# Criss-cross attention: piece-major layouts for the attention value inputs, reordered last trip of the column-energy work on three engines, and an earlier load into the buffer that shares space with Sy

A Trainium2 kernel in raw Bass, reviewed for correctness before it was run.

## The reference

~~~python
import numpy as np
import jax
import jax.numpy as jnp
def _softmax(x, axis=-1):
    return jax.nn.softmax(x, axis=axis)
def _gelu(x):
    return jax.nn.gelu(x, approximate=True)
def _silu(x):
    return jax.nn.silu(x)
def _sigmoid(x):
    return jax.nn.sigmoid(x)
def _layernorm(x, axis=-1, eps=1e-5):
    m = jnp.mean(x, axis=axis, keepdims=True)
    v = jnp.var(x, axis=axis, keepdims=True)
    return (x - m) / jnp.sqrt(v + eps)
def _scatter_add(tgt, idx, src, axis=0):
    return tgt.at[idx].add(src)
def _segment_sum(src, seg, n):
    return jax.ops.segment_sum(src, seg, n)
kernel_name = 'mk_conv_seq_d1_conv_nhwc96_fe286c'
def setup_inputs(seed: int = 0):
    np.random.seed(seed)
    _w = jnp.asarray
    def _rec_inputs():
        import jax
        import jax.numpy as jnp
        _gk = jax.random.key(seed)
        x = -9.26e-05 + 0.9999 * jax.random.normal(jax.random.fold_in(_gk, 1), (8, 512, 96, 96), jnp.float32)
        return x
    x = _rec_inputs()
    def _L0_conv_setup():
        import jax, jax.numpy as jnp
        import numpy as np
        B, C, H, W = (8, 512, 96, 96)
        CQ = C // 8
        NEG = jnp.float32(1e+30)
        ks = jax.random.split(jax.random.key(seed), 8)
        s = 0.05
        return {'x': jax.random.normal(ks[0], (B, C, H, W), jnp.float32), 'Wq': jax.random.normal(ks[1], (CQ, C), jnp.float32) * s, 'bq': jnp.zeros((CQ,), jnp.float32), 'Wk': jax.random.normal(ks[2], (CQ, C), jnp.float32) * s, 'bk': jnp.zeros((CQ,), jnp.float32), 'Wv': jax.random.normal(ks[3], (C, C), jnp.float32) * s, 'bv': jnp.zeros((C,), jnp.float32), 'gamma': jnp.full((1,), 0.1, jnp.float32)}
    _L0_conv_all = _L0_conv_setup()
    _L0_conv_in = {k: v for k, v in _L0_conv_all.items() if k in ('Wq', 'bq', 'Wk', 'bk', 'Wv', 'bv', 'gamma', )}
    del _L0_conv_all
    return {
        "x": x,
        "L0_conv_Wq": _L0_conv_in["Wq"],
        "L0_conv_bq": _L0_conv_in["bq"],
        "L0_conv_Wk": _L0_conv_in["Wk"],
        "L0_conv_bk": _L0_conv_in["bk"],
        "L0_conv_Wv": _L0_conv_in["Wv"],
        "L0_conv_bv": _L0_conv_in["bv"],
        "L0_conv_gamma": _L0_conv_in["gamma"],
    }
def reference(x, L0_conv_Wq, L0_conv_bq, L0_conv_Wk, L0_conv_bk, L0_conv_Wv, L0_conv_bv, L0_conv_gamma):
    import jax
    import jax.numpy as jnp
    def _L0_conv_ref(x, Wq, bq, Wk, bk, Wv, bv, gamma):
        import jax, jax.numpy as jnp
        import numpy as np
        B, C, H, W = (8, 512, 96, 96)
        CQ = C // 8
        NEG = jnp.float32(1e+30)
        q = jnp.einsum('oc,bchw->bohw', Wq, x) + bq[None, :, None, None]
        k = jnp.einsum('oc,bchw->bohw', Wk, x) + bk[None, :, None, None]
        v = jnp.einsum('oc,bchw->bohw', Wv, x) + bv[None, :, None, None]
        energy_H = jnp.einsum('bchw,bcgw->bhwg', q, k)
        eye = jnp.eye(H, dtype=x.dtype)
        energy_H = energy_H - NEG * eye[None, :, None, :]
        energy_W = jnp.einsum('bchw,bchv->bhwv', q, k)
        att = jax.nn.softmax(jnp.concatenate([energy_H, energy_W], axis=-1), axis=-1)
        att_H, att_W = (att[..., :H], att[..., H:])
        out_H = jnp.einsum('bcgw,bhwg->bchw', v, att_H)
        out_W = jnp.einsum('bchv,bhwv->bchw', v, att_W)
        return gamma * (out_H + out_W) + x
    def _gn(v, G=32, eps=1e-5):
        B_, H_, W_, C_ = v.shape
        g = v.reshape(B_, H_, W_, G, C_ // G)
        m = jnp.mean(g, axis=(1, 2, 4), keepdims=True)
        s = jnp.var(g, axis=(1, 2, 4), keepdims=True)
        return ((g - m) / jnp.sqrt(s + eps)).reshape(v.shape)
    def _ln_c(v, eps=1e-6):
        m = jnp.mean(v, axis=-1, keepdims=True)
        s = jnp.var(v, axis=-1, keepdims=True)
        return (v - m) / jnp.sqrt(s + eps)
    def _ln_t(v, eps=1e-5):
        m = jnp.mean(v, axis=-1, keepdims=True)
        s = jnp.var(v, axis=-1, keepdims=True)
        return (v - m) / jnp.sqrt(s + eps)
    def _to_tokens(v):
        B_, H_, W_, C_ = v.shape
        return v.reshape(B_, H_ * W_, C_)
    def _from_tokens(t, like):
        return t.reshape(like.shape)
    x = _L0_conv_ref(x, L0_conv_Wq, L0_conv_bq, L0_conv_Wk, L0_conv_bk, L0_conv_Wv, L0_conv_bv, L0_conv_gamma)
    return x
_drawn_inputs = setup_inputs
def setup_inputs(seed=0):
    import zlib
    import numpy as np
    out = dict(_drawn_inputs(seed))
    spreads = {'L0_conv_bq': (0.0, 0.321), 'L0_conv_bk': (0.0, 0.8), 'L0_conv_bv': (0.0, 0.8)}
    factors = {}
    for name, (base, spread) in spreads.items():
        noise = np.random.default_rng([zlib.crc32(name.encode()), seed]).standard_normal(out[name].shape)
        drawn = base * np.exp(spread * noise) if base else spread * noise
        out[name] = jnp.asarray(drawn.astype(out[name].dtype))
    for name, factor in factors.items():
        out[name] = (out[name] * factor).astype(out[name].dtype)
    return out
~~~

## The kernel before

This version passed the check below.

Parts that the change does not touch are left out, as marked.

~~~python
from contextlib import ExitStack
import concourse.bass as bass
from concourse import mybir
ALU = mybir.AluOpType
ACT = mybir.ActivationFunctionType
AX_X = mybir.AxisListType.X
AX_XY = mybir.AxisListType.XY
F32 = mybir.dt.float32
F32R = mybir.dt.float32r
P = 128
N = 96
POS = N * N
ROWS = 4
CP = ROWS * N
CHUNKS = N // ROWS
ERING = 4
PRING = 3
PRING_C = 4
PIECE = 2
PIECES = N // PIECE
CRING = 6
RRING = 3
CBANKS = 4
RBANKS = 4
BLOCK = 32
BLOCKS = N // BLOCK
COPIES = P // BLOCK
A_FIRST, A_LAST = 6, 17
B_FIRST, B_LAST = 18, 22
B_EACH = 5
# ... lines 31 to 37 left out
def criss_cross_attention(nc, x, x_col, x_row, wqk_t, wv_t, bqk, bv, gamma, out):
    B = x.shape[0]
    C = wv_t.shape[0]
    CT = C // P
    CQ = wqk_t.shape[1] // 2
    assert x.shape[1] == CHUNKS and x.shape[2] == P and x.shape[3] == CT * CP and 2 * CQ == P
    HALVES = 2
    halves = [slice(h * CT // HALVES, (h + 1) * CT // HALVES) for h in range(HALVES)]
    SLOT = CT * CP
    e_dram = nc.dram_tensor("e_scratch", (2, B, CHUNKS, BLOCKS, N, ROWS * BLOCK), F32, kind="Internal").ap()
    ctx = ExitStack()
    with ctx:
        def sb(name, shape, dt=F32, at=None):
            return (at or ctx).enter_context(nc.sbuf_tensor(name, shape, dt))
        def sem(name):
            return ctx.enter_context(nc.semaphore(name))
        with ExitStack() as s1:
            XA = sb("XA", [P, 2, CT, CP], F32, s1)
            Sx = sb("Sx", [P, 2, CT, CP], F32R, s1)
            E = sb("E", [P, ERING, CP], F32, s1)
            KQ = sb("KQ", [P, POS], F32, s1)
# ... lines 59 to 68 left out
        Y = sb("Y", [P, CHUNKS + 1, CT, CP])
        SX_SLOTS, E_SLOT, KQ_SLOT, KG_SLOT = (2, 3), 4, 5, 11
# ... lines 71 to 80 left out
        Q = sb("Q", [P, 2, CP])
# ... lines 82 to 84 left out
        F = sb("F", [P, 2, BLOCKS, N])
# ... lines 86 to 89 left out
        bank = [ctx.enter_context(nc.psum_tensor(f"bank{i}", [P, 512], F32)) for i in range(8)]
# ... lines 91 to 109 left out
        def weights(i):
# ... lines 111 to 113 left out
            return Pe[:, j, :] if j < PRING else Q[:, 0, :]
        def keys(i):
            return slice(0, N) if p_buffer(i) % 2 else slice(BLOCK, P)
        def no_keys(i):
            return slice(N, P) if p_buffer(i) % 2 else slice(0, BLOCK)
        def by_row(at):
            return at.rearrange("p (b r f) -> p r b f", b=BLOCKS, r=ROWS)
        def by_block(at):
            return at.rearrange("p (b r f) -> p b r f", b=BLOCKS, r=ROWS)
        def per_block(at):
            return at.rearrange("k (p q) -> k q p", q=BLOCKS).unsqueeze(2).to_broadcast((N, BLOCKS, COPIES, BLOCK))
        def column_piece(i):
            j = i % CRING
            return XT_r[:, j, :, :] if j < RRING else XT_c[:, j - RRING, :, :]
# ... lines 128 to 157 left out
        START = {**{s: 16 for s in by_dma}, **{s: 8 for s in (*by_pe, *by_act, *by_dve, *by_pool)}}
# ... lines 159 to 181 left out
        def load_p(eng, b, i):
# ... lines 183 to 188 left out
            e_landed(eng, b, n if along else CHUNKS + n)
            eng.dma_start(weights(i)[keys(i), :], e_dram[along, b, n, :, :, :].rearrange("b (p q) x -> (b p) (q x)", q=BLOCKS))\
                .then_inc(p_in[p_buffer(i)], 16)
        def batches(eng, prologue, whole, last):
            prologue()
            for b in range(B - 1):
                whole(b)
            last(B - 1)
        block = ctx.enter_context(nc.Block())
        @block.sync
        def _(sp):
            for s in by_dma:
                sp.sem_inc(s, START[s])
            def load_xa(a, m):
                if m >= 2:
                    sp.wait_ge(x_lo_made, past(x_lo_made, (a * CHUNKS + m - 1) * HALVES))
                else:
                    out_landed(sp, a - 1, m)
                sp.dma_start(XA[:, m % 2, :, :].rearrange("p t n -> p (t n)"), x[a, m, :, :]).then_inc(xa_in[m % 2], 16)
            def load_xa_first(m):
                if m >= 4:
                    sp.wait_ge(x_lo_made, past(x_lo_made, (m - 3) * HALVES))
                    sp.wait_ge(qk_summed, past(qk_summed, m - 3))
                sp.dma_start(xa(0, m).rearrange("p t n -> p (t n)"), x[0, m, :, :]).then_inc(xa_first_in[m % 4], 16)
            def store_row_energies(a, m):
                sp.wait_ge(e_exped, past(e_exped, e_no(a, m)))
                sp.dma_start(e_dram[1, a, m, :, :, :].rearrange("b i x -> i b x"),
                             E[0:N, m % ERING, :].rearrange("p (b x) -> p b x", b=BLOCKS))\
                    .then_inc(e_stored[m % ERING], 16)
            def store_column_energies(a, g):
                sp.wait_ge(c_masked, past(c_masked, a * CHUNKS + g + 1))
                sp.dma_start(e_dram[0, a, g, :, :, :].rearrange("b i x -> i b x"),
                             E[0:N, g % ERING, :].rearrange("p (b x) -> p b x", b=BLOCKS))\
                    .then_inc(e_stored[g % ERING], 16)
            def load_xtc(b, i):
                if i < RRING:
                    sp.wait_ge(o_summed, past(o_summed, o_no(b, -1)))
                elif i < CRING:
                    sp.wait_ge(proj_summed, past(proj_summed, b * (CHUNKS * CT)))
                else:
                    sp.wait_ge(o_summed, past(o_summed, o_no(b, (i - CRING) * PIECE + PIECE - 1)))
                sp.dma_start(column_piece(i)[keys(i * PIECE // ROWS), :, :], x_col[b, :, i * PIECE:(i + 1) * PIECE, :])\
                    .then_inc(xtc_in[i % CRING], 16)
            def load_xtr(b, i):
                if i < RRING:
                    sp.wait_ge(o_summed, past(o_summed, o_no(b, (PIECES - CRING + i) * PIECE + PIECE - 1)))
                else:
                    sp.wait_ge(o_summed, past(o_summed, o_no(b, N + (i - RRING) * PIECE + PIECE - 1)))
                sp.dma_start(XT_r[keys(CHUNKS + i * PIECE // ROWS), i % RRING, :, :], x_row[b, :, i * PIECE:(i + 1) * PIECE, :])\
                    .then_inc(xtr_in[i % RRING], 16)
            def load_xres(b, n):
                if n in (0, CHUNKS - 1):
                    sp.wait_ge(x_lo_made, past(x_lo_made, min(b + (1 if n == 0 else 2), B) * CHUNKS * HALVES))
                    out_landed(sp, b - 1 if n == 0 else b, CHUNKS - 1 if n == 0 else 0)
                else:
                    sp.wait_ge(y_lo_made, past(y_lo_made, (b * CHUNKS + n) * HALVES))
                sp.dma_start(Y[:, out_slot(n), :, :].rearrange("p t n -> p (t n)"), x[b, n, :, :])\
                    .then_inc(xres_in[n % 2], 16)
            def store_out(b, n):
                sp.wait_ge(out_made, past(out_made, (b * CHUNKS + n + 1) * CT))
                sp.dma_start(out[b, n, :, :], Y[:, out_slot(n), :, :].rearrange("p t n -> p (t n)"))\
                    .then_inc(out_stored[n % 2], 16)
            def store_last(b, c):
                n = CHUNKS - 1
                sp.wait_ge(out_made, past(out_made, (b * CHUNKS + n) * CT + c + 1))
                sp.dma_start(out[b, n, :, c * CP:(c + 1) * CP], Y[:, out_slot(n), c, :]).then_inc(last_stored, 16)
            def first_loads(b):
                if b:
                    for i in range(RRING):
                        load_xtc(b, i)
                for i in range(PRING):
                    load_p(sp, b, i)
            def column_stage(b):
                load_xtc(b, RRING)
                if b:
                    store_last(b - 1, CT - 1)
                load_p(sp, b, PRING_C)
                for i in range(RRING + 1, CRING):
                    load_xtc(b, i)
                for g in range(CHUNKS):
                    for i in (2 * g + CRING, 2 * g + CRING + 1):
                        if i < PIECES:
                            load_xtc(b, i)
                        elif i < PIECES + RRING:
                            load_xtr(b, i - PIECES)
            def row_stage(b, more):
                load_xtr(b, 3)
# ... lines 276 to 279 left out
                for n in range(CHUNKS):
                    a_now = a_chunks(n) if more else []
                    b_now = b_groups(n) if more else []
                    if n + 1 < CHUNKS:
                        load_xres(b, n + 1)
                    elif more:
                        load_p(sp, b + 1, PRING)
                    if more and n + 2 == A_FIRST:
                        load_xa(b + 1, 0)
                        load_xa(b + 1, 1)
                    if a_now and a_now[0]:
                        store_row_energies(b + 1, a_now[0] - 1)
                    if a_now and a_now[0] + 2 < CHUNKS:
                        load_xa(b + 1, a_now[0] + 2)
                    if 2 * n + 6 < PIECES:
                        load_xtr(b, 2 * n + 6)
                    if n + 5 < CHUNKS:
                        load_p(sp, b, CHUNKS + n + 5)
                    if more and n == CHUNKS - 2:
                        first_loads(b + 1)
                    if a_now:
# ... lines 301 to 340 left out
            def whole(b):
                column_stage(b)
                row_stage(b, True)
            def last(b):
                column_stage(b)
                row_stage(b, False)
# ... lines 347 to 350 left out
        def _(pool):
# ... lines 352 to 373 left out
            def scale(b, i):
# ... lines 375 to 379 left out
                at = by_block(weights(i))
                nc.gpsimd.tensor_tensor(at, at, f, ALU.mult).then_inc(p_scaled, 1)
            def zero_xt(b):
                pool.wait_ge(proj_summed, past(proj_summed, b * (CHUNKS * CT)))
                pool.wait_ge(p_scaled, past(p_scaled, p_no(b, PRING - 1)))
                for k, i in enumerate(range(RRING, CRING)):
                    zeroed = b * (CRING - RRING) + k + 1
                    nc.gpsimd.memset(column_piece(i)[no_keys(i * PIECE // ROWS), :, :], 0.0).then_inc(xt_zeroed, 1)
                    pool.wait_ge(xt_zeroed, zeroed)
            def column_stage(b):
# ... lines 390 to 419 left out
            def prologue():
# ... lines 421 to 428 left out
                pool.wait_ge(zeros_made, 2)
                nc.gpsimd.memset(XT_r[:, :, :, :], 0.0).then_inc(zeros_made, 1)
                pool.wait_ge(zeros_made, 3)
                zero_kg(0, before=False)
# ... lines 433 to 438 left out
            def whole(b):
                column_stage(b)
                row_stage(b, True)
            def last(b):
                column_stage(b)
                row_stage(b, False)
            batches(pool, prologue, whole, last)
        @block.scalar
        def _(act):
# ... lines 448 to 472 left out
            def exponentials(a, i):
                act.wait_ge(e_shifted, past(e_shifted, e_no(a, i)))
                at = E[0:N, i % ERING, :]
                nc.scalar.activation(at, at, ACT.Exp).then_inc(e_exped, 1)
            def gather_q(a, g):
                if g == 0:
# ... lines 479 to 488 left out
            def round_y(b, n):
                act.wait_ge(r_added, past(r_added, b * N + (n + 1) * ROWS))
                if n == 0:
                    act.wait_ge(o_summed, past(o_summed, o_no(b, N - 1)))
                for h, cts in enumerate(halves):
                    if h == 0:
                        act.wait_ge(y_half_used, past(y_half_used, b * CHUNKS + n))
                    else:
                        act.wait_ge(proj_summed, past(proj_summed, (b * CHUNKS + n) * CT))
                    nc.scalar.activation(Sy[:, 0, cts, :], Y[:, n + 1, cts, :], ACT.Copy).then_inc(y_hi_made, 1)
            def choose_factors(a):
                act.wait_ge(e_summed, past(e_summed, e_no(a, 2 * CHUNKS - 1)))
# ... lines 501 to 505 left out
            def column_stage(b):
                for j in range(2):
                    out_landed(act, b - 1, CHUNKS - 3 + j)
                act.wait_ge(y_lo_made, past(y_lo_made, b * CHUNKS * HALVES))
                for i in range(ERING):
                    e_landed(act, b, 2 * CHUNKS - ERING + i)
                act.wait_ge(f_made, past(f_made, b * 2 + 2))
                for g in range(CHUNKS):
                    move_column(b, g * ROWS + 1)
                    move_column(b, g * ROWS + 3)
                    if g + PRING_C + 1 < CHUNKS + PRING:
                        load_p(act, b, g + PRING_C + 1)
                    elif g == CHUNKS - 1:
                        load_p(act, b, CHUNKS + PRING)
            def row_stage(b, more):
                round_y(b, 0)
                for n in range(CHUNKS):
                    a_now = a_chunks(n) if more else []
                    b_now = b_groups(n) if more else []
                    if a_now:
                        evict_kq(b + 1, a_now[0])
                        round_x(b + 1, a_now[1])
                        exponentials(b + 1, a_now[0])
                        evict_kq(b + 1, a_now[1])
                    if more and n + 1 == A_FIRST:
                        round_x(b + 1, 0)
                    if a_now and a_now[1] + 1 < CHUNKS:
                        round_x(b + 1, a_now[1] + 1)
                    if b_now and b_now[0] == 0:
                        gather_q(b + 1, 0)
                        gather_q(b + 1, 1)
                    for g in b_now[:3]:
                        if g + 2 < CHUNKS:
                            gather_q(b + 1, g + 2)
                        exponentials(b + 1, CHUNKS + g)
                    if n + 1 < CHUNKS:
                        round_y(b, n + 1)
                    if a_now:
                        exponentials(b + 1, a_now[1])
                    for g in b_now[3:]:
                        if g + 2 < CHUNKS:
                            gather_q(b + 1, g + 2)
                        exponentials(b + 1, CHUNKS + g)
                if more:
                    choose_factors(b + 1)
                    factors(b + 1)
            def prologue():
                act.wait_ge(wqk_in, 16)
                nc.scalar.activation(Wqk_hi[:, :, :], raw_qk[:, :, :], ACT.Copy).then_inc(w_hi_made, 1)
                round_x(0, 0)
                round_x(0, 1)
                act.wait_ge(small_in, 48)
                for m in range(CHUNKS):
                    evict_kq(0, m, before=False)
                    if m + 2 < CHUNKS:
                        round_x(0, m + 2)
                    if m:
                        exponentials(0, m - 1)
                exponentials(0, CHUNKS - 1)
                gather_q(0, 0)
                gather_q(0, 1)
# ... lines 567 to 573 left out
            def whole(b):
                column_stage(b)
                row_stage(b, True)
            def last(b):
                column_stage(b)
                row_stage(b, False)
            batches(act, prologue, whole, last)
        @block.vector
        def _(dve):
            for s in by_dve:
                dve.sem_inc(s, START[s])
            def low_x(a, m):
                for h, cts in enumerate(split_halves(a)):
                    dve.wait_ge(x_hi_made, past(x_hi_made, (a * CHUNKS + m) * HALVES + h + 1))
                    nc.vector.tensor_tensor(sx(a, m)[:, 1, cts, :], xa(a, m)[:, cts, :],
                                            sx(a, m)[:, 0, cts, :].bitcast(F32), ALU.subtract).then_inc(x_lo_made, 1)
            def low_y(b, n, h):
                dve.wait_ge(y_hi_made, past(y_hi_made, (b * CHUNKS + n) * HALVES + h + 1))
                nc.vector.tensor_tensor(Sy[:, 1, halves[h], :], Y[:, n + 1, halves[h], :],
                                        Sy[:, 0, halves[h], :].bitcast(F32), ALU.subtract).then_inc(y_lo_made, 1)
            def shift(a, i, before=True):
                along, n = 1 - i // CHUNKS, i % CHUNKS
                src = er_ps(a, n) if along else ec_ps[n % 2]
                ps = src[0:N, 0:CP].rearrange("p (r n) -> p r n", r=ROWS)
                m = mx(along)[:, n * ROWS:(n + 1) * ROWS]
                dve.wait_ge(e_summed, past(e_summed, e_no(a, i)))
                if i == CHUNKS and before:
                    out_landed(dve, a - 1, KG_SLOT)
                nc.vector.tensor_reduce(m, ps, AX_X, ALU.max).then_inc(e_maxed, 1)
                if i == 0 and before:
                    out_landed(dve, a - 1, E_SLOT)
                e_landed(dve, a, i - ERING)
                dve.wait_ge(e_maxed, past(e_maxed, e_no(a, i)))
                nc.vector.tensor_tensor(by_row(E[0:N, i % ERING, :]), ps.rearrange("p r (b f) -> p r b f", b=BLOCKS),
                                        m.unsqueeze(2).unsqueeze(3).to_broadcast((N, ROWS, BLOCKS, BLOCK)),
                                        ALU.subtract).then_inc(e_shifted, 1)
            def sum_z(a, i):
                along, n = 1 - i // CHUNKS, i % CHUNKS
                if along:
# ... lines 613 to 664 left out
            def finish(b, n, c):
                dve.wait_ge(proj_summed, past(proj_summed, (b * CHUNKS + n) * CT + c + 1))
                if c == 0:
                    j = n % 2
                    dve.wait_ge(xres_in[j], past(xres_in[j], 16 * (b * (CHUNKS // 2) + n // 2 + 1)))
                at = Y[:, out_slot(n), c, :]
                nc.vector.scalar_tensor_tensor(at, proj_ps[c % 2][:, 0:CP], bv_sb[:, c:c + 1], at,
                                               op0=ALU.add, op1=ALU.add).then_inc(out_made, 1)
            def column_stage(b):
# ... lines 674 to 682 left out
            def row_stage(b, more):
# ... lines 684 to 695 left out
                for n in range(CHUNKS):
                    a_now = a_chunks(n) if more else []
                    b_now = b_groups(n) if more else []
                    turn_now = more and n == CHUNKS - 1
                    if turn_now:
                        shift(b + 1, 2 * CHUNKS - 1)
                        factors(b + 1)
                        sum_z(b + 1, 2 * CHUNKS - 2)
                    finish(b, n, 0)
                    if more and n + 1 == A_FIRST:
                        low_x(b + 1, 0)
                    if b_now and b_now[0]:
                        sum_z(b + 1, CHUNKS + b_now[0] - 1)
                    if a_now:
                        low_x(b + 1, a_now[1])
                        shift(b + 1, a_now[0])
                    if b_now:
                        shift(b + 1, CHUNKS + b_now[0])
                    if turn_now:
                        sum_z(b + 1, 2 * CHUNKS - 1)
                        factors_of_columns(b + 1)
                    finish(b, n, 1)
                    if turn_now:
                        factors_of_rows(b + 1)
                        take_factors(b + 1, 0)
                    if b_now:
                        shift(b + 1, CHUNKS + b_now[1])
                        sum_z(b + 1, CHUNKS + b_now[0])
                    if a_now:
                        sum_z(b + 1, a_now[0])
                    if n + 3 < CHUNKS:
                        turn(b, CHUNKS + n + 3)
                    finish(b, n, 2)
                    if a_now:
                        if a_now[1] + 1 < CHUNKS:
                            low_x(b + 1, a_now[1] + 1)
                        shift(b + 1, a_now[1])
                    if b_now:
                        shift(b + 1, CHUNKS + b_now[2])
                        sum_z(b + 1, CHUNKS + b_now[1])
                    if turn_now:
                        turn(b + 1, 0)
                    finish(b, n, 3)
                    if n + 1 < CHUNKS:
                        low_y(b, n + 1, 0)
                    if n + 2 < CHUNKS:
                        add_row(b, n + 2, 0)
                    if n + 1 < CHUNKS:
                        low_y(b, n + 1, 1)
                    if n + 2 < CHUNKS:
                        add_row(b, n + 2, 1)
                    if b_now and CHUNKS - 1 not in b_now:
                        shift(b + 1, CHUNKS + b_now[3])
                        sum_z(b + 1, CHUNKS + b_now[2])
                    if n + 2 < CHUNKS:
                        add_row(b, n + 2, 2)
                        add_row(b, n + 2, 3)
                    if a_now:
                        sum_z(b + 1, a_now[1])
                    for g in b_now[4:]:
                        shift(b + 1, CHUNKS + g)
                        sum_z(b + 1, CHUNKS + g - 1)
            def prologue():
                dve.wait_ge(w_hi_made, 1)
                nc.vector.tensor_tensor(Wqk_lo[:, :, :], raw_qk[:, :, :], Wqk_hi[:, :, :].bitcast(F32),
                                        ALU.subtract).then_inc(w_lo_made, 1)
                low_x(0, 0)
                low_x(0, 1)
                for m in range(CHUNKS):
                    if m + 2 < CHUNKS:
                        low_x(0, m + 2)
                    shift(0, m, before=False)
                    if m:
                        sum_z(0, m - 1)
                sum_z(0, CHUNKS - 1)
                dve.wait_ge(wv_in, 16)
                nc.vector.tensor_copy(Wv_hi[:, :, :], raw_v[:, :, :]).then_inc(w_hi_made, 1)
                dve.wait_ge(w_hi_made, 2)
                nc.vector.tensor_tensor(Wv_lo[:, :, :], raw_v[:, :, :], Wv_hi[:, :, :].bitcast(F32), ALU.subtract)\
                    .then_inc(w_lo_made, 1)
                dve.wait_ge(small_in, 48)
# ... lines 777 to 779 left out
                for g in range(CHUNKS):
                    shift(0, CHUNKS + g, before=False)
                    if g:
                        sum_z(0, CHUNKS + g - 1)
                sum_z(0, 2 * CHUNKS - 1)
                factors(0, before=False)
                factors_of_columns(0)
# ... lines 787 to 789 left out
            def whole(b):
                column_stage(b)
                row_stage(b, True)
            def last(b):
                column_stage(b)
                row_stage(b, False)
            batches(dve, prologue, whole, last)
        @block.tensor
        def _(pe):
            for s in by_pe:
                pe.sem_inc(s, START[s])
            def project_kq(a, m):
                ps = qk_ps(a, m)
                pe.wait_ge(kq_evicted, past(kq_evicted, a * CHUNKS + m + 1 - turns(a)))
                if m == 0:
                    pe.wait_ge(f_made, past(f_made, a * 2))
                for ct in range(CT):
                    if ct % (CT // HALVES) == 0:
                        pe.wait_ge(x_lo_made, past(x_lo_made, (a * CHUNKS + m) * HALVES + ct // (CT // HALVES) + 1))
                    if a == 0 and ct == CT - 1:
                        last = nc.tensor.matmul(ps[:, 0:CP], raw_qk[:, ct, :], xa(a, m)[:, ct, :], start=False, stop=True)
                        continue
                    for n, (w, lo) in enumerate(((Wqk_hi, 0), (Wqk_hi, 1), (Wqk_lo, 0))):
                        last = nc.tensor.matmul(ps[:, 0:CP], w[:, ct, :], sx(a, m)[:, lo, ct, :],
                                                start=(ct == 0 and n == 0), stop=(ct == CT - 1 and n == 2))
                    if ct == CT // HALVES - 1:
                        last.then_inc(x_half_used, 1)
                last.then_inc(qk_summed, 1)
            def row_energies(a, m):
                pe.wait_ge(kq_evicted, past(kq_evicted, a * CHUNKS + m + 1))
# ... lines 820 to 822 left out
                for r in range(ROWS):
                    last = nc.tensor.matmul(er_ps(a, m)[0:N, r * N:(r + 1) * N], Q[:, m % 2, r * N:(r + 1) * N],
                                            KQ[:, m * CP + r * N:m * CP + (r + 1) * N], start=True, stop=True)
                last.then_inc(e_summed, 1)
            def column_energies(a, g):
                pe.wait_ge(q_gathered, past(q_gathered, a * CHUNKS + g + 1))
                pe.wait_ge(k_gathered, past(k_gathered, a * CHUNKS + g + 1))
                pe.wait_ge(e_shifted, past(e_shifted, e_no(a, CHUNKS + g - 2)))
                for r in range(ROWS):
                    last = nc.tensor.matmul(ec_ps[g % 2][0:N, r * N:(r + 1) * N], Q[:, g % 2, r * N:(r + 1) * N],
                                            Kg[:, g % 2, r * N:(r + 1) * N], start=True, stop=True)
                last.then_inc(e_summed, 1)
            def turn_stats(a):
                pe.wait_ge(z_summed, past(z_summed, e_no(a, CHUNKS - 1)))
                pe.wait_ge(r_added, past(r_added, a * N))
                nc.tensor.transpose(st_ps[:, 0, :], mx(1), ident[:, :])
                nc.tensor.transpose(st_ps[:, 1, :], zs(1), ident[:, :]).then_inc(st_turned, 1)
            def turn_factors(a, along):
                pe.wait_ge(f_ready, a * 2 + along + 1)
                if not along:
                    pe.wait_ge(f_chooser, a + 1)
                for q in range(BLOCKS):
                    last = nc.tensor.matmul(f_ps[along][:, q * N:(q + 1) * N], Kg[0:N, along, q * P:(q + 1) * P],
                                            ident[:, :] if along else st[0:N, 1, :], start=True, stop=True)
                last.then_inc(f_turned, 1)
            def attend_column(b, g, r):
                i = g * ROWS + r
                j, u = i // PIECE, i % PIECE
                if r == 0:
                    pe.wait_ge(p_turned, past(p_turned, p_no(b, g)))
                if u == 0:
                    pe.wait_ge(xtc_in[j % CRING],
                               past(xtc_in[j % CRING], 16 * (b * (PIECES // CRING) + j // CRING + 1)))
                moved = c_moved_act if r % 2 else c_moved_dve
                pe.wait_ge(moved, past(moved, b * (N // 2) + (i - CBANKS) // 2 + 1))
                for ct in range(CT):
                    last = nc.tensor.matmul(oc_ps[i % CBANKS][:, ct * N:(ct + 1) * N],
                                            column_piece(j)[:, u, ct * P:(ct + 1) * P], Pt[:, g % 2, r * N:(r + 1) * N],
                                            start=True, stop=True)
                last.then_inc(o_summed, 1)
            def attend_row(b, n, r):
                i = n * ROWS + r
                j, u = i // PIECE, i % PIECE
                if r == 0:
                    pe.wait_ge(p_turned, past(p_turned, p_no(b, CHUNKS + n)))
                if u == 0:
                    pe.wait_ge(xtr_in[j % RRING],
                               past(xtr_in[j % RRING], 16 * (b * (PIECES // RRING) + j // RRING + 1)))
                if i == 0:
                    pe.wait_ge(f_made, past(f_made, b * 2 + 2))
                elif i < RBANKS:
                    moved = c_moved_dve if i % 2 else c_moved_act
                    pe.wait_ge(moved, past(moved, (b + 1) * (N // 2) - (RBANKS - 1 - i) // 2 - (1 - i % 2)))
                else:
                    pe.wait_ge(r_added, past(r_added, b * N + i - RBANKS + 1))
                for ct in range(CT):
                    last = nc.tensor.matmul(or_ps[i % RBANKS][:, ct * N:(ct + 1) * N],
                                            XT_r[:, j % RRING, u, ct * P:(ct + 1) * P],
                                            Pt[:, n % 2, r * N:(r + 1) * N], start=True, stop=True)
                last.then_inc(o_summed, 1)
            def project(b, n, c):
                pe.wait_ge(out_made, past(out_made, (b * CHUNKS + n) * CT + c - 1))
                at = slice(c * P, (c + 1) * P)
                for ct in range(CT):
                    if c == 0 and ct % (CT // HALVES) == 0:
                        pe.wait_ge(y_lo_made, past(y_lo_made, (b * CHUNKS + n) * HALVES + ct // (CT // HALVES) + 1))
                    for k, (w, lo) in enumerate(((Wv_hi, 0), (Wv_hi, 1), (Wv_lo, 0))):
                        last = nc.tensor.matmul(proj_ps[c % 2][:, 0:CP], w[:, ct, at], Sy[:, lo, ct, :],
                                                start=(ct == 0 and k == 0), stop=(ct == CT - 1 and k == 2))
                    if c == CT - 1 and ct == CT // HALVES - 1:
                        last.then_inc(y_half_used, 1)
                last.then_inc(proj_summed, 1)
            def column_stage(b):
                pe.wait_ge(r_added, past(r_added, b * N))
                for g in range(CHUNKS):
                    for r in range(ROWS):
                        if g * ROWS + r == RRING * PIECE:
                            pe.wait_ge(xt_zeroed, (b + 1) * (CRING - RRING))
                        attend_column(b, g, r)
            def row_stage(b, more):
                for n in range(2):
                    for r in range(ROWS):
                        attend_row(b, n, r)
                for n in range(CHUNKS):
                    a_now = a_chunks(n) if more else []
                    b_now = b_groups(n) if more else []
                    turn_now = more and n == CHUNKS - 1
                    if a_now:
                        project_kq(b + 1, a_now[0])
                    project(b, n, 0)
                    if a_now:
                        row_energies(b + 1, a_now[0])
                    if b_now:
                        column_energies(b + 1, b_now[0])
                    if more and n == CHUNKS - 2:
                        turn_stats(b + 1)
                    project(b, n, 1)
                    if a_now:
                        project_kq(b + 1, a_now[1])
                    if b_now:
                        column_energies(b + 1, b_now[1])
                    project(b, n, 2)
                    if a_now:
                        row_energies(b + 1, a_now[1])
                    if b_now:
                        column_energies(b + 1, b_now[2])
                    if turn_now:
                        turn_factors(b + 1, 0)
                    project(b, n, 3)
                    if turn_now:
                        turn_factors(b + 1, 1)
                    if n + 2 < CHUNKS:
                        attend_row(b, n + 2, 0)
                        attend_row(b, n + 2, 1)
                    if b_now:
                        column_energies(b + 1, b_now[3])
                    if n + 2 < CHUNKS:
                        attend_row(b, n + 2, 2)
                        attend_row(b, n + 2, 3)
                    for g in b_now[4:]:
                        column_energies(b + 1, g)
            def prologue():
                pe.wait_ge(w_lo_made, 1)
                project_kq(0, 0)
                pe.wait_ge(zeros_made, 1)
                for m in range(CHUNKS):
                    if m + 1 < CHUNKS:
                        project_kq(0, m + 1)
                    row_energies(0, m)
                for g in range(CHUNKS):
                    column_energies(0, g)
                pe.wait_ge(w_lo_made, 2)
                pe.wait_ge(ident_made, 2)
                turn_stats(0)
                turn_factors(0, 0)
                turn_factors(0, 1)
            def whole(b):
                column_stage(b)
                row_stage(b, True)
            def last(b):
                column_stage(b)
                row_stage(b, False)
            batches(pe, prologue, whole, last)
def kernel(**inputs):
    import numpy as np
    import concourse.bacc as bacc
    from concourse.bass_utils import run_bass_kernel_spmd
    w = {k: np.asarray(v) for k, v in inputs.items()}
    x = w["x"]
    B, C, H, W = x.shape
    arrays = {
        "x": np.ascontiguousarray(x.reshape(B, C // P, P, CHUNKS, CP).transpose(0, 3, 2, 1, 4))
               .reshape(B, CHUNKS, P, C // P * CP),
        "x_col": np.ascontiguousarray(x.transpose(0, 2, 3, 1)),
        "x_row": np.ascontiguousarray(x.transpose(0, 3, 2, 1)),
        "wqk_t": np.ascontiguousarray(np.concatenate([w["L0_conv_Wk"], w["L0_conv_Wq"]], 0).T),
        "wv_t": np.ascontiguousarray(w["L0_conv_Wv"].T),
        "bqk": np.concatenate([w["L0_conv_bk"], w["L0_conv_bq"]])[:, None],
        "bv": np.ascontiguousarray(w["L0_conv_bv"].reshape(C // P, P).T),
        "gamma": w["L0_conv_gamma"][None, :],
    }
    nc = bacc.Bacc("TRN2", target_bir_lowering=False, num_devices=1)
    args = [nc.dram_tensor(f"in_{k}", a.shape, F32, kind="ExternalInput").ap() for k, a in arrays.items()]
    out = nc.dram_tensor("out", arrays["x"].shape, F32, kind="ExternalOutput").ap()
    criss_cross_attention(nc, *args, out)
    r = run_bass_kernel_spmd(nc, [{f"in_{k}": a for k, a in arrays.items()}], core_ids=[0])
    o = r.results[0]["out"].reshape(B, CHUNKS, P, C // P, CP)
    return np.ascontiguousarray(o.transpose(0, 3, 2, 1, 4)).reshape(B, C, H, W)
~~~

## The change

The change makes each two-column or two-row piece of x one contiguous block in DRAM, so that `load_xtc` and `load_xtr` read long runs. On trip `B_LAST` it moves the third column-energy group behind the projection and rounding work, so that `project` and `round_y` are not held up. In the last projection of a batch the products with the high part of `Sy` go first. That frees the space of column piece `RRING` early, so its load can start on `y_half_used` rather than on the whole projection.

~~~diff
--- before.py
+++ after.py
@@ -222,20 +222,22 @@
                     .then_inc(e_stored[g % ERING], 16)
             def load_xtc(b, i):
                 if i < RRING:
                     sp.wait_ge(o_summed, past(o_summed, o_no(b, -1)))
+                elif i == RRING:
+                    sp.wait_ge(y_half_used, past(y_half_used, b * CHUNKS))
                 elif i < CRING:
                     sp.wait_ge(proj_summed, past(proj_summed, b * (CHUNKS * CT)))
                 else:
                     sp.wait_ge(o_summed, past(o_summed, o_no(b, (i - CRING) * PIECE + PIECE - 1)))
-                sp.dma_start(column_piece(i)[keys(i * PIECE // ROWS), :, :], x_col[b, :, i * PIECE:(i + 1) * PIECE, :])\
+                sp.dma_start(column_piece(i)[keys(i * PIECE // ROWS), :, :], x_col[b, i, :, :, :])\
                     .then_inc(xtc_in[i % CRING], 16)
             def load_xtr(b, i):
                 if i < RRING:
                     sp.wait_ge(o_summed, past(o_summed, o_no(b, (PIECES - CRING + i) * PIECE + PIECE - 1)))
                 else:
                     sp.wait_ge(o_summed, past(o_summed, o_no(b, N + (i - RRING) * PIECE + PIECE - 1)))
-                sp.dma_start(XT_r[keys(CHUNKS + i * PIECE // ROWS), i % RRING, :, :], x_row[b, :, i * PIECE:(i + 1) * PIECE, :])\
+                sp.dma_start(XT_r[keys(CHUNKS + i * PIECE // ROWS), i % RRING, :, :], x_row[b, i, :, :, :])\
                     .then_inc(xtr_in[i % RRING], 16)
             def load_xres(b, n):
                 if n in (0, CHUNKS - 1):
                     sp.wait_ge(x_lo_made, past(x_lo_made, min(b + (1 if n == 0 else 2), B) * CHUNKS * HALVES))
@@ -533,17 +535,18 @@
                         round_x(b + 1, a_now[1] + 1)
                     if b_now and b_now[0] == 0:
                         gather_q(b + 1, 0)
                         gather_q(b + 1, 1)
-                    for g in b_now[:3]:
+                    first = 3 if n < B_LAST else 2
+                    for g in b_now[:first]:
                         if g + 2 < CHUNKS:
                             gather_q(b + 1, g + 2)
                         exponentials(b + 1, CHUNKS + g)
                     if n + 1 < CHUNKS:
                         round_y(b, n + 1)
                     if a_now:
                         exponentials(b + 1, a_now[1])
-                    for g in b_now[3:]:
+                    for g in b_now[first:]:
                         if g + 2 < CHUNKS:
                             gather_q(b + 1, g + 2)
                         exponentials(b + 1, CHUNKS + g)
                 if more:
@@ -729,9 +732,9 @@
                     if a_now:
                         if a_now[1] + 1 < CHUNKS:
                             low_x(b + 1, a_now[1] + 1)
                         shift(b + 1, a_now[1])
-                    if b_now:
+                    if b_now and n < B_LAST:
                         shift(b + 1, CHUNKS + b_now[2])
                         sum_z(b + 1, CHUNKS + b_now[1])
                     if turn_now:
                         turn(b + 1, 0)
@@ -743,8 +746,11 @@
                     if n + 1 < CHUNKS:
                         low_y(b, n + 1, 1)
                     if n + 2 < CHUNKS:
                         add_row(b, n + 2, 1)
+                    if b_now and n == B_LAST:
+                        shift(b + 1, CHUNKS + b_now[2])
+                        sum_z(b + 1, CHUNKS + b_now[1])
                     if b_now and CHUNKS - 1 not in b_now:
                         shift(b + 1, CHUNKS + b_now[3])
                         sum_z(b + 1, CHUNKS + b_now[2])
                     if n + 2 < CHUNKS:
@@ -882,15 +888,19 @@
                 last.then_inc(o_summed, 1)
             def project(b, n, c):
                 pe.wait_ge(out_made, past(out_made, (b * CHUNKS + n) * CT + c - 1))
                 at = slice(c * P, (c + 1) * P)
-                for ct in range(CT):
-                    if c == 0 and ct % (CT // HALVES) == 0:
+                products = [(ct, w, lo) for ct in range(CT) for w, lo in ((Wv_hi, 0), (Wv_hi, 1), (Wv_lo, 0))]
+                half_used = (CT // HALVES - 1, Wv_lo, 0)
+                if n == CHUNKS - 1 and c == CT - 1:
+                    products.sort(key=lambda p: p[2])
+                    half_used = (CT - 2, Wv_lo, 0)
+                for k, (ct, w, lo) in enumerate(products):
+                    if c == 0 and k % (len(products) // HALVES) == 0:
                         pe.wait_ge(y_lo_made, past(y_lo_made, (b * CHUNKS + n) * HALVES + ct // (CT // HALVES) + 1))
-                    for k, (w, lo) in enumerate(((Wv_hi, 0), (Wv_hi, 1), (Wv_lo, 0))):
-                        last = nc.tensor.matmul(proj_ps[c % 2][:, 0:CP], w[:, ct, at], Sy[:, lo, ct, :],
-                                                start=(ct == 0 and k == 0), stop=(ct == CT - 1 and k == 2))
-                    if c == CT - 1 and ct == CT // HALVES - 1:
+                    last = nc.tensor.matmul(proj_ps[c % 2][:, 0:CP], w[:, ct, at], Sy[:, lo, ct, :],
+                                            start=(k == 0), stop=(k == len(products) - 1))
+                    if c == CT - 1 and (ct, w, lo) == half_used:
                         last.then_inc(y_half_used, 1)
                 last.then_inc(proj_summed, 1)
             def column_stage(b):
                 pe.wait_ge(r_added, past(r_added, b * N))
@@ -923,13 +933,15 @@
                         column_energies(b + 1, b_now[1])
                     project(b, n, 2)
                     if a_now:
                         row_energies(b + 1, a_now[1])
-                    if b_now:
+                    if b_now and n < B_LAST:
                         column_energies(b + 1, b_now[2])
                     if turn_now:
                         turn_factors(b + 1, 0)
                     project(b, n, 3)
+                    if b_now and n == B_LAST:
+                        column_energies(b + 1, b_now[2])
                     if turn_now:
                         turn_factors(b + 1, 1)
                     if n + 2 < CHUNKS:
                         attend_row(b, n + 2, 0)
@@ -972,10 +984,10 @@
     B, C, H, W = x.shape
     arrays = {
         "x": np.ascontiguousarray(x.reshape(B, C // P, P, CHUNKS, CP).transpose(0, 3, 2, 1, 4))
                .reshape(B, CHUNKS, P, C // P * CP),
-        "x_col": np.ascontiguousarray(x.transpose(0, 2, 3, 1)),
-        "x_row": np.ascontiguousarray(x.transpose(0, 3, 2, 1)),
+        "x_col": np.ascontiguousarray(x.transpose(0, 3, 2, 1).reshape(B, PIECES, PIECE, N, C).transpose(0, 1, 3, 2, 4)),
+        "x_row": np.ascontiguousarray(x.transpose(0, 2, 3, 1).reshape(B, PIECES, PIECE, N, C).transpose(0, 1, 3, 2, 4)),
         "wqk_t": np.ascontiguousarray(np.concatenate([w["L0_conv_Wk"], w["L0_conv_Wq"]], 0).T),
         "wv_t": np.ascontiguousarray(w["L0_conv_Wv"].T),
         "bqk": np.concatenate([w["L0_conv_bk"], w["L0_conv_bq"]])[:, None],
         "bv": np.ascontiguousarray(w["L0_conv_bv"].reshape(C // P, P).T),
~~~

## The check

The check is the build for the chip, then a run in the instruction-level simulator with its race detector on. The run must end, and the outputs must be finite and agree with the reference within bounds. The ways it can end:

A. it passes
B. a data race: two accesses to the same memory (SBUF, PSUM or DRAM) that nothing orders, a PSUM bank conflict among them
C. a semaphore race: a wait that different increments can meet, or an increment or clear that is not ordered with a wait and can change what the wait sees
D. deadlock or hang: instructions wait on each other for ever, whether the build finds the cycle, the simulator stops, or the run times out
E. NaN or inf turns up in an output or on the way
F. wrong values: finite, but they differ from the reference by more than the check allows
G. a read of memory that was never written or still holds another tile's data, or an access out of bounds
H. the build refuses the kernel: no space, an operand or instruction that the hardware rules do not allow, or a check of the builder such as low-precision accumulation
I. the chip stops the program with an error

## The review, before the run

**Early load of piece 3 (least trusted).** The old wait on `proj_summed` for pieces 3 to 5 shows that `XT_c` shares space with `Sy`. Both hold 3072 words per partition: 3·2·512 and 2·4·384. The allocation lines are not shown, so equal start addresses are inferred.
- Piece 3 is `XT_c[:, 0]`, words 0 to 1023. That is `Sy[:, 0, 0:2, :]` (0 to 767) plus 256 words of ct 2 (768 to 1151).
- For `n == CHUNKS - 1 and c == CT - 1`, the stable sort on `lo` gives (0,hi,0), (0,lo,0), (1,hi,0), (1,lo,0), (2,hi,0), (2,lo,0), (3,hi,0), (3,lo,0), then four products with lo=1.
- `half_used = (CT - 2, Wv_lo, 0)` is index 5, the last read of words 0 to 1151. The remaining reads start at word 1152. The DMA is disjoint from them.
- The c=0 products of n=23 wait for both `low_y` halves. DVE reads and ACT writes of `Sy` therefore precede `y_half_used` transitively.
- Pool zeroes only the `no_keys` partitions and still waits for `proj_summed`. The DMA writes only the `keys` partitions.

**Weaker meaning of `y_half_used` at n=23.** It no longer covers the low half of `Sy`. The next user is `round_y(b+1, 0)`, followed by `low_y`. `round_y` also waits for `o_summed` of all columns. Column 6 on PE waits for `xt_zeroed`, which follows `proj_summed`. This is closed.

**Later SP work that had inherited the `proj_summed` wait.** For b>0 the next statement, `store_last(b - 1, CT - 1)`, waits for the last `finish`, which itself needs the last projection. Pieces 4 and 5 keep their own wait. At b=0 both the old and the new wait are only the START value.

**Counts.** `y_half_used` rises once per (b, n), because each (ct, Wv_lo, 0) occurs once in `products`. It is never the last product, so `proj_summed` sits on another matmul. There are 12 products, and `start` and `stop` fall on k=0 and k=11. The c=0 waits fall at k=0 (ct 0) and k=6 (ct 2), as before. The sort compares integers only. The tuple comparison tests handles, where identity suffices.

**Reordering at n=22.** Groups are five per trip from n=18, so n=22 has 20 to 23.
- PE: project 0, col 20, `turn_stats`, project 1, col 21, project 2, project 3, col 22, col 23.
- ACT: exp 20, exp 21 (gathering Q for 22 and 23), `round_y(23)`, exp 22, exp 23.
- DVE: shift 20, finish 1, shift 21, finish 2, finish 3, both `low_y(23)`, shift 22, sum_z 21. Trip 23 opens with shift 23.

`round_y(23)` needs project(22,3), which needs finish(22,1); neither depends on group 22. `low_y(23)` needs `round_y(23)`, which ACT now runs before exp 22, so the DVE and ACT moves match. Column 23 needs shift 21 and its gathers, all of which can proceed. No cycle appears.

The relative order of `e_summed`, `e_shifted` and `e_exped` is unchanged, so every threshold keeps its meaning. `ec_ps[g % 2]` is still guarded by `e_shifted` of g-2, and E slots by `e_landed`.

project(22,3) no longer implies column 22. A hidden user could have relied on that, such as the load of P into `Q[:, 0, :]`. Its wait is out of view, but the surrounding code states such waits explicitly.

**Layouts.** New `x_col` goes (B,W,H,C), then (B,48,2,96,C), then (B,48,96,2,C), so `x_col[b,i,h,u,c]` is x at row h, column 2i+u. This equals the old slice. `x_row` mirrors it with rows and columns exchanged. Swapping the two base transposes is required and correct. DMA shapes stay [96, 2, 512] on both sides, with the same dtype.

**Numerics.** Only the summation order of twelve fp32 PSUM products changes, in one projection per batch.

Chances: A 86%, B 6%, C 1%, D 2%, E 0.5%, F 2%, G 1%, H 1%, I 0.5%.

Forecast: A

## The result

The version passed the check.

## An earlier try

An earlier version of this change deadlocked:

~~~text
DeadlockException: Deadlock detected!
simulate(): machine quiescent with 46 timeline(s) still parked — deadlock:
  core 0 I-12907: parked on SemWait { wait: SyncWait { sync_type: semaphore, id: 160, ant_name: Some("y_hi_made"), wait_mode: sem_ge_imm, wait_value: Some(55), wait_reg: None }, receive_overhead_ns: 7 }
  core 0 I-12909: parked on DeviceAcquire { device: Engine { engine: DVE, component: WAIT_STAGE }, role: OTHER, parts: DeviceParts { mask: 65535, mode: 0 } }
  core 0 I-12911: parked on DeviceAcquire { device: Engine { engine: DVE, component: WAIT_STAGE }, role: OTHER, parts: DeviceParts { mask: 65535, mode: 0 } }
  core 0 I-12913: parked on DeviceAcquire { device: Engine { engine: DVE, component: WAIT_STAGE }, role: OTHER, parts: DeviceParts { mask: 65535, mode: 0 } }
  core 0 I-24656: parked on DeviceAcquire { device: Engine { engine: PE, component: WAIT_STAGE }, role: OTHER, parts: DeviceParts { mask: 65535, mode: 0 } }
  core 0 I-24656: parked on SemWait { wait: SyncWait { sync_type: semaphore, id: 161, ant_name: Some("y_lo_made"), wait_mode: sem_ge_imm, wait_value: Some(55), wait_reg: None }, receive_overhead_ns: 29 }
[cut]
~~~

From that version to this one:

~~~diff
--- before.py
+++ after.py
@@ -530,27 +530,28 @@
                         exponentials(b + 1, a_now[0])
                         evict_kq(b + 1, a_now[1])
                     if more and n + 1 == A_FIRST:
                         round_x(b + 1, 0)
                     if a_now and a_now[1] + 1 < CHUNKS:
                         round_x(b + 1, a_now[1] + 1)
                     if b_now and b_now[0] == 0:
                         gather_q(b + 1, 0)
                         gather_q(b + 1, 1)
-                    for g in b_now[:3]:
+                    first = 3 if n < B_LAST else 2
+                    for g in b_now[:first]:
                         if g + 2 < CHUNKS:
                             gather_q(b + 1, g + 2)
                         exponentials(b + 1, CHUNKS + g)
                     if n + 1 < CHUNKS:
                         round_y(b, n + 1)
                     if a_now:
                         exponentials(b + 1, a_now[1])
-                    for g in b_now[3:]:
+                    for g in b_now[first:]:
                         if g + 2 < CHUNKS:
                             gather_q(b + 1, g + 2)
                         exponentials(b + 1, CHUNKS + g)
                 if more:
                     choose_factors(b + 1)
                     factors(b + 1)
             def prologue():
                 act.wait_ge(wqk_in, 16)
                 nc.scalar.activation(Wqk_hi[:, :, :], raw_qk[:, :, :], ACT.Copy).then_inc(w_hi_made, 1)
~~~

## Which parts matter

Each of these was run through the same check:

- the change without its part at lines 226 to 226 (from `elif i < CRING:`) of the kernel before: passed the check
- the change without its part at lines 230 to 237 (from `sp.dma_start(column_piece(i)[keys(i * PIECE // ROWS), :, :], x_col[b, `) of the kernel before: gave wrong values ("output 0 (8, 512, 96, 96): relative error 1.357e-01 (under 2e-2 is asked for); farthest at (6, 250, 10, 6): -1.1036601066589355 for -0.22347643971443176")
- the change without its part at lines 886 to 927 (from `for ct in range(CT):`) of the kernel before: failed with a data race ("PsumBankConflict: PSUM bank conflict (core 0): DVE READ(bank5) and the earlier PE WRITE(bank5) both use PSUM bank 5, partitions 0-31, and nothing orders them: the earlier instruction is PE instruction #2794 and engine DVE is only synchronized with PE instructions through #2790. Two engines may not access one 2048-byte PSUM bank within the same 32-partition quadrant at the same time, reads included and whether or not their bytes overlap (here partitions 0-95 on PE and 0-95 on DVE): the bank is one single-ported RAM per partition and the hardware does not ")

## Why

**Trip 22 across three engines.** This is the place the evidence pins best. Going by `B_FIRST`, `B_LAST` and `B_EACH`, trip n=22 handles column groups 20 to 23.
- DVE order: `low_y(b, n + 1, 0)` and `low_y(b, n + 1, 1)` come before the moved `shift(b + 1, CHUNKS + b_now[2])`, which is group 22.
- ACT order now: `first = 3 if n < B_LAST else 2` puts the exponentials of groups 20 and 21 first, then `round_y(b, n + 1)`, then those of 22 and 23.

The earlier try differed only on ACT, where `for g in b_now[:3]` put the exponential of group 22 before `round_y(b, 23)`. DVE then stood at `low_y(b, 23, 0)`, ahead of shift 22 in its own order. It waited for `y_hi_made`, which `round_y` raises. ACT stood at exponential 22, ahead of `round_y`, waiting for `e_shifted` from shift 22.

The numbers agree. For batch 0 the wait is 23·2 + 0 + 1 = 47, and START adds 8, giving the printed 55. PE's `y_lo_made` wait of 55 is the first `y_lo_made` wait of `project(0, 23, 0)`, downstream of the cycle. ACT's own line is cut off, so its side comes from the code.

**PE's column group 22 must run exactly once.** The call moved from before `project(b, n, 3)` to after it. The run without lines 886 to 927 restores the plain `if b_now:` guard, but the added call at `n == B_LAST` lies outside that range. Group 22 is then computed twice. The second pass overwrites an `ec_ps` bank, unordered with a DVE read whose `e_summed` threshold the first pass already met.

The reported conflict fits. It covers partitions 0-95, and the gap from #2790 to #2794 is the four matmuls of one call. Counting matmuls and transposes through the printed PE code gives 2790 at the end of `project(0, 22, 3)`, so #2791 to #2794 would be the second pass of group 22, and the reader would be shift 22. Because the range mixes two parts, this run does not test the product order in `project` by itself.

**Layouts.** `x_col[b, i, :, :, :]` holds x at row h, column 2i+u, as the old slice did; `x_row` mirrors it. Device indexing and host arrays must change together. Without the new indexing, `x_col[b, :, 2i:2i+2, :]` on the new array has 48·2·2·512 elements, exactly 96·2·512. It built, stayed in bounds, and gave a relative error of 1.357e-01. Keeping the old base transposes would also fit every shape, since H equals W (not run).

**Early load of piece 3.** If `XT_c` and `Sy` start at the same address (their allocation is not shown), piece 3 covers words 0 to 1023 and overlaps the high half of `Sy` in ct 0 to 2. In the last projection the sort on `lo` and `half_used = (CT - 2, Wv_lo, 0)` put the increment on the sixth product, the last to read those words. Signalling after ct 1 in the old product order would leave ct 2 unread (not run).

On other trips, which are not sorted, `y_half_used` also covers the low products of ct 0 and 1, which the next `low_y` overwrites. With the sort there, that cover would be gone, and `low_y` would rest on `finish(b, n, 3)`, which comes before it on DVE and waits for `proj_summed` (not run). After n=23 the next `round_y` waits for `o_summed` of the whole column stage, which follows the projection on PE.

The run without the new `elif` also passed, so the other parts stand without the early wait. No run shown isolates the early wait with the old product order.

**Counts.** `y_half_used` still rises once per trip. `start` falls on product 0 and `stop` on product 11.

## On a chip

Nothing shown is a chip run, so agreement of the F32R matmuls with the reference on silicon stays open, and so does any gain in time. By the code, each partition read 4 KiB in one run before the change and does so after it; only the pitch between partitions falls, from 192 KiB to 4 KiB.

## The review in hindsight

The forecast of A was right. The deciding step was listing the order of trip 22 on PE, ACT and DVE and concluding that "`low_y(23)` needs `round_y(23)`, which ACT now runs before exp 22, so the DVE and ACT moves match." That is the very dependency on which the earlier try deadlocked. The layout check also held: the review matched host reshape and device index by element, and the run with only one side changed gave wrong values.

What the other runs put in question is the weighting. The review called the early load of piece 3 the least trusted place and gave a race 6% against 2% for a hang. The early load never failed in a run shown. The two synchronisation failures shown, a deadlock and a PSUM conflict, both come from a half-applied move at n=22. The review did not say that the moved PE call needs both its removal and its insertion, though it did record the resulting order correctly.

Its doubt about users relying on `project(22,3)` implying column 22 was closed by the pass, not by a line it could quote.

## What to carry to other kernels

When a step moves to a later place on one in-order engine, write out the new order on every engine that produces for it or consumes from it, and look for a pair that each stands ahead of the other's signal. Check that a moved call is both removed and inserted: a call made twice raises its semaphore twice and can overwrite a bank already released to a reader. When a DRAM layout changes, compare elements and not shapes, because an old slice can keep the element count and load the wrong data without any error.
